# A change to a kernel

A Trainium2 kernel in Tile. Each change is traced through the code before it is run; then its result is given, and at the end why.

## The inputs

From the reference program:

~~~python
kernel_name = 'mk_conv_preact_d2_conv_nchw384_25aa02'
def setup_inputs(seed: int = 0):
    np.random.seed(seed)
    _w = jnp.asarray
    def _rec_inputs():
        import jax
        import jax.numpy as jnp
        _gk = jax.random.key(seed)
        x = -0.0001538 + 1 * jax.random.normal(jax.random.fold_in(_gk, 1), (4, 384, 64, 64), jnp.float32)
        return x
    x = _rec_inputs()
    def _L0_conv_setup():
        import jax, jax.numpy as jnp
        import numpy as np
        DIM = 384
        D_STATE = 16
        D_CONV = 4
        EXPAND = 2
        D_INNER = EXPAND * DIM
        DT_RANK = DIM // 16
        B_SZ, H_SP, W_SP = (4, 64, 64)
        def _silu(v):
            return v * jax.nn.sigmoid(v)
        key = jax.random.key(seed)
        ks = jax.random.split(key, 12)
        s = lambda k, shape, scale: jax.random.normal(k, shape, dtype=jnp.float32) * scale
        x = jax.random.normal(ks[0], (B_SZ, DIM, H_SP, W_SP), dtype=jnp.float32)
        inputs = {'x': x, 'ln_w': jnp.ones((DIM,), jnp.float32), 'ln_b': jnp.zeros((DIM,), jnp.float32), 'in_proj_w': s(ks[1], (2 * D_INNER, DIM), DIM ** (-0.5)), 'conv_w': s(ks[2], (D_INNER, 1, D_CONV), D_CONV ** (-0.5)), 'conv_b': s(ks[3], (D_INNER,), 0.02), 'x_proj_w': s(ks[4], (DT_RANK + 2 * D_STATE, D_INNER), D_INNER ** (-0.5)), 'dt_w': s(ks[5], (D_INNER, DT_RANK), DT_RANK ** (-0.5)), 'dt_b': s(ks[6], (D_INNER,), 0.5) - 4.0, 'A_log': jnp.log(jnp.broadcast_to(jnp.arange(1, D_STATE + 1, dtype=jnp.float32), (D_INNER, D_STATE))), 'D': jnp.ones((D_INNER,), jnp.float32), 'out_proj_w': s(ks[7], (DIM, D_INNER), D_INNER ** (-0.5))}
        return inputs
    _L0_conv_all = _L0_conv_setup()
    _L0_conv_in = {k: v for k, v in _L0_conv_all.items() if k in ('ln_w', 'ln_b', 'in_proj_w', 'conv_w', 'conv_b', 'x_proj_w', 'dt_w', 'dt_b', 'A_log', 'D', 'out_proj_w', )}
    del _L0_conv_all
    def _L1_conv_setup():
        import jax, jax.numpy as jnp
        import numpy as np
        K, P, S, HEADS = (3, 1, 2, 12)
        key = jax.random.key(seed)
        ks = jax.random.split(key, 6)
        B, C, H, W = (8, 384, 64, 64)
        k4h = K ** 4 * HEADS
        return {'x': jax.random.normal(ks[0], (B, C, H, W), jnp.float32), 'attn_w': jax.random.normal(ks[1], (k4h, C), jnp.float32) * 0.02, 'attn_b': jnp.zeros((k4h,), jnp.float32), 'conv_w': jax.random.normal(ks[2], (K * K * C, C), jnp.float32) * np.sqrt(2.0 / (K * K * C)), 'proj_w': jax.random.normal(ks[3], (C, C), jnp.float32) * 0.02, 'proj_b': jnp.zeros((C,), jnp.float32)}
    _L1_conv_all = _L1_conv_setup()
    _L1_conv_in = {k: v for k, v in _L1_conv_all.items() if k in ('attn_w', 'attn_b', 'conv_w', 'proj_w', 'proj_b', )}
    del _L1_conv_all
    return {
        "x": x,
        "L0_conv_ln_w": _L0_conv_in["ln_w"],
        "L0_conv_ln_b": _L0_conv_in["ln_b"],
        "L0_conv_in_proj_w": _L0_conv_in["in_proj_w"],
        "L0_conv_conv_w": _L0_conv_in["conv_w"],
        "L0_conv_conv_b": _L0_conv_in["conv_b"],
        "L0_conv_x_proj_w": _L0_conv_in["x_proj_w"],
        "L0_conv_dt_w": _L0_conv_in["dt_w"],
        "L0_conv_dt_b": _L0_conv_in["dt_b"],
        "L0_conv_A_log": _L0_conv_in["A_log"],
        "L0_conv_D": _L0_conv_in["D"],
        "L0_conv_out_proj_w": _L0_conv_in["out_proj_w"],
        "L1_conv_attn_w": _L1_conv_in["attn_w"],
        "L1_conv_attn_b": _L1_conv_in["attn_b"],
        "L1_conv_conv_w": _L1_conv_in["conv_w"],
        "L1_conv_proj_w": _L1_conv_in["proj_w"],
        "L1_conv_proj_b": _L1_conv_in["proj_b"],
    }
~~~

## The kernel

This version passes the check below. Parts that the changes do not touch are left out, as marked.

~~~python
import concourse.bass as bass
import concourse.tile as tile
from concourse import mybir
from concourse._compat import with_exitstack
F32 = mybir.dt.float32
AF = mybir.ActivationFunctionType
ALU = mybir.AluOpType
AX = mybir.AxisListType
P = 128
C = 384
NCB = C // P
DI = 768
NJ = DI // P
NS = 16
RK = 24
KC = 4
TM = 241
CG = 32
NQ = DI // CG
NG = NS // 4
# ... lines 21 to 81 stand in the diff
    lnb = load("lnb", [P, NCB])
    win = load("win", [P, NCB, 2 * DI])
    cw = load("cw", [P, NJ, KC])
# ... lines 85 to 93 stand in the diff
    wout = load("wout", [P, NJ, NCB, P])
    cdiag = wp.tile([P, NJ, KC, P], F32, tag="cdiag", name="cdiag")
# ... lines 96 to 324 stand in the diff
    B, _, H, W = out.shape
    NR = 4
    NW = W // 2
    NT = H // (2 * NR)
    ROWS = 2 * NR + 1
    NA = HEADS * KK * KK
    NH = NA // 2
    scale = float(HD) ** -0.5
    _, ident, _, _ = consts
    wp = ctx.enter_context(tc.tile_pool(name="wp1", bufs=1))
    io = ctx.enter_context(tc.tile_pool(name="io1", bufs=2))
    act = ctx.enter_context(tc.tile_pool(name="act1", bufs=2))
    pa = ctx.enter_context(tc.tile_pool(name="pa", bufs=1, space=bass.MemoryType.PSUM))
    pv = ctx.enter_context(tc.tile_pool(name="pv", bufs=2, space=bass.MemoryType.PSUM))
    pt = ctx.enter_context(tc.tile_pool(name="pt", bufs=2, space=bass.MemoryType.PSUM))
    po = ctx.enter_context(tc.tile_pool(name="po", bufs=2, space=bass.MemoryType.PSUM))
    def load(name, shape):
        t = wp.tile(shape, F32, tag=name, name=name)
        nc.sync.dma_start(t, w[name])
        return t
    wa = load("wa", [P, NCB, NA])
    ab = load("ab", [1, NA])
    wv = load("wv", [P, NCB, KK, C])
    wpr = load("wpr", [P, NCB, NCB, P])
    pb = load("pb", [P, NCB])
    ones = wp.tile([1, P], F32, tag="ones", name="ones")
    nc.gpsimd.memset(ones, 1.0)
    nc.vector.tensor_scalar_mul(wa, wa, 0.25)
    carry = None
    for b in range(B):
        for t in range(NT):
            first, last = t == 0, t == NT - 1
            lo = 1 if first else 0
            xr = io.tile([P, NCB, ROWS, W], F32, tag="xr", name="xr")
            for cb in range(NCB):
                nc.sync.dma_start(
                    xr[:, cb, lo:, :],
                    x1[b, :, (2 * NR * t + lo - 1) * W : (2 * NR * t + ROWS - 1) * W].rearrange(
                        "(p cb) (r w) -> p cb r w", cb=NCB, w=W
                    )[:, cb],
                )
            xp = act.tile([P, 3, NCB, ROWS, NW], F32, tag="xp", name="xp")
            nc.gpsimd.memset(xp[:, 0, :, :, 0:1], 0.0)
            if first:
                nc.gpsimd.memset(xp[:, :, :, 0, :], 0.0)
            for kj in range(3):
                j0 = 1 if kj == 0 else 0
                w0 = 2 * j0 + kj - 1
                for odd in range(2):
                    r0 = 1 if odd else 2 * lo
                    i0 = NR + 1 if odd else lo
                    i1 = ROWS if odd else NR + 1
                    nc.scalar.activation(
                        xp[:, kj, :, i0:i1, j0:],
                        xr[:, :, r0:ROWS:2, w0 : W - 2 + kj : 2],
                        AF.Identity,
                        bias=bi1[:, b : b + 1],
                        scale=sc1[:, b : b + 1],
                    )
            xf = xp.rearrange("p kj cb r w -> p kj cb (r w)")
            def pixel(q):
                ki, kj = divmod(q, 3)
                row = (0, NR + 1, 1)[ki]
                return xf[:, kj, :, row * NW : (row + NR) * NW]
            t2 = act.tile([P, NCB, NR * NW], F32, tag="t2", name="t2")
            t3 = act.tile([P, NCB, NR * NW], F32, tag="t3", name="t3")
            nc.vector.tensor_add(t2, pixel(4), pixel(5))
            nc.vector.tensor_add(t3, pixel(7), pixel(8))
            nc.vector.tensor_add(t2, t2, t3)
            psa = pa.tile([P, 2, 512], F32, tag="psa", name="psa")
            for h in range(2):
                nc.tensor.matmul(
                    psa[:, h, :NH], ones, ab[:, h * NH : (h + 1) * NH], start=True, stop=False
                )
                for cb in range(NCB):
                    nc.tensor.matmul(
                        psa[:, h, :NH],
                        t2[:, cb, :],
                        wa[:, cb, h * NH : (h + 1) * NH],
                        start=False,
                        stop=(cb == NCB - 1),
                    )
            at = act.tile([P, 2, NH // KK, KK], F32, tag="at", name="at")
            mx = act.tile([P, 2, NH // KK], F32, tag="mx", name="mx")
            for h in range(2):
                logits = psa[:, h, :NH].rearrange("p (a q) -> p a q", q=KK)
                nc.vector.reduce_max(mx[:, h, :], logits, AX.X)
                nc.vector.tensor_sub(
                    at[:, h], logits, mx[:, h, :].unsqueeze(2).to_broadcast([P, NH // KK, KK])
                )
            nc.scalar.activation(at, at, AF.Exp, scale=scale)
            rs = act.tile([P, 2, NH // KK], F32, tag="rs", name="rs1")
            nc.vector.reduce_sum(rs, at, AX.X)
            nc.vector.reciprocal(rs, rs)
            nc.vector.tensor_mul(at, at, rs.unsqueeze(3).to_broadcast([P, 2, NH // KK, KK]))
            a4 = at.rearrange("p h a q -> p (h a q)").rearrange("p (n o q) -> p n o q", n=HEADS, q=KK)
            acc = act.tile([P, KK, C], F32, tag="acc", name="acc")
            for q in range(KK):
                pix = pixel(q)
                psv = pv.tile([P, C], F32, tag="psv", name="psv")
# ... lines 425 to 432 left out
                prod = acc if q == 0 else act.tile([P, KK, C], F32, tag="prod", name="prod", bufs=3)
                nc.vector.tensor_mul(
                    prod.rearrange("p o (n d) -> p n o d", d=HD),
                    a4[:, :, :, q : q + 1].to_broadcast([P, HEADS, KK, HD]),
                    psv.rearrange("p (n d) -> p n d", d=HD).unsqueeze(2).to_broadcast([P, HEADS, KK, HD]),
# ... lines 438 to 442 left out
            if first:
# ... lines 444 to 447 left out
            for o in range(KK):
                ki, kj = divmod(o, 3)
                pst = pt.tile([P, NCB, P], F32, tag="pst", name="pst")
                for cb in range(NCB):
                    nc.tensor.transpose(pst[:, cb, :], acc[:, o, cb * P : (cb + 1) * P], ident)
                dst = fold[:, :, ki : ki + 2 * NR - 1 : 2, kj : kj + W - 1 : 2]
                nc.vector.tensor_add(dst, dst, pst.rearrange("p cb (r w) -> p cb r w", w=NW))
            carry = fold
            ot = io.tile([P, NCB, ROWS, W], F32, tag="ot", name="ot")
            spans = [(lo, 2 * NR)] + ([(2 * NR, ROWS)] if last else [])
            for r0, r1 in spans:
                n = (r1 - r0) * W
                for cb in range(NCB):
                    pso = po.tile([P, 512], F32, tag="pso", name="pso")
                    for cc in range(NCB):
                        nc.tensor.matmul(
                            pso[:, :n],
                            wpr[:, cc, cb, :],
                            fold[:, cc, r0:r1, 1 : W + 1],
                            start=(cc == 0),
                            stop=(cc == NCB - 1),
                        )
                    nc.vector.scalar_tensor_tensor(
                        ot[:, cb, r0:r1, :],
                        pso[:, :n].rearrange("p (r w) -> p r w", w=W),
                        pb[:, cb : cb + 1],
                        xr[:, cb, r0:r1, :],
                        ALU.add,
                        ALU.add,
                    )
            hi = spans[-1][1]
            y0 = 2 * NR * t - 1
            for cb in range(NCB):
                nc.sync.dma_start(
                    out[b].rearrange("(p cb) h w -> p cb h w", cb=NCB)[:, cb, y0 + lo : y0 + hi, :],
                    ot[:, cb, lo:hi, :],
                )
@with_exitstack
def layers(ctx, tc, w, out):
    nc = tc.nc
    x = w["x"]
    B, _, H, W = x.shape
    dram = ctx.enter_context(tc.tile_pool(name="dram", bufs=1, space=bass.MemoryType.DRAM))
    cp = ctx.enter_context(tc.tile_pool(name="cp", bufs=1))
    x1 = dram.tile([B, C, H * W], F32, tag="x1", name="x1")
    blk12 = cp.tile([P, P], F32, tag="blk12", name="blk12")
    nc.sync.dma_start(blk12, w["blk12"])
    ident = cp.tile([P, P], F32, tag="ident", name="ident")
    nc.sync.dma_start(ident, w["ident"])
    eps = cp.tile([P, 1], F32, tag="eps", name="eps")
    nc.gpsimd.memset(eps, 1e-5)
    one = cp.tile([P, 1], F32, tag="one", name="one")
    nc.gpsimd.memset(one, 1.0)
    sc1 = cp.tile([P, B], F32, tag="sc1", name="sc1")
    bi1 = cp.tile([P, B], F32, tag="bi1", name="bi1")
    consts = (blk12, ident, eps, one)
    mamba_layer(tc, x.rearrange("b c h w -> b c (h w)"), w, x1, sc1, bi1, consts)
    outlook_layer(tc, x1, w, out, sc1, bi1, consts)
def layouts(inputs):
    import numpy as np
    g = {k: np.asarray(v) for k, v in inputs.items()}
    c = np.ascontiguousarray
    def inner(v):
        v = v.reshape(NJ, P, *v.shape[1:])
        return c(np.swapaxes(v, 0, 1))
    a = {}
    a["x"] = c(g["x"])
    a["lnw"] = c(g["L0_conv_ln_w"].reshape(P, NCB))
    a["lnb"] = c(g["L0_conv_ln_b"].reshape(P, NCB))
    a["win"] = c(g["L0_conv_in_proj_w"].T.reshape(P, NCB, 2 * DI))
    a["cw"] = inner(g["L0_conv_conv_w"].reshape(DI, KC))
    a["cbias"] = inner(g["L0_conv_conv_b"])
    wx = g["L0_conv_x_proj_w"]
    a["wx"] = inner(np.concatenate([wx[RK:], wx[:RK]], 0).T)
    a["wdt"] = c(g["L0_conv_dt_w"].T)
    a["dtb"] = inner(g["L0_conv_dt_b"])
    a["alog"] = c(
        g["L0_conv_A_log"].reshape(NQ, CG, NG, 4).transpose(3, 1, 0, 2).reshape(P, NQ, NG)
    )
    a["dvec"] = inner(g["L0_conv_D"])
    a["wout"] = c(inner(g["L0_conv_out_proj_w"].T).reshape(P, NJ, P, NCB).transpose(0, 1, 3, 2))
    a["wa"] = c(g["L1_conv_attn_w"].T.reshape(P, NCB, -1))
    a["ab"] = c(g["L1_conv_attn_b"].reshape(1, -1))
    a["wv"] = c(g["L1_conv_conv_w"].reshape(KK, C, C).transpose(2, 0, 1).reshape(P, NCB, KK, C))
    wpr = g["L1_conv_proj_w"].T.reshape(NCB, P, P, NCB)
    a["wpr"] = c(wpr.transpose(1, 0, 3, 2))
    a["pb"] = c(g["L1_conv_proj_b"].reshape(P, NCB))
    f = np.float32
    a["ident"] = np.eye(P, dtype=f)
    a["avg"] = np.full((P, P), 1.0 / C, f)
# ... lines 538 to 546 stand in the diff
    import concourse.bacc as bacc
    from concourse.bass_utils import run_bass_kernel_spmd
    arrays = {f"in_{k}": v for k, v in layouts(inputs).items()}
    nc = bacc.Bacc("TRN2", target_bir_lowering=False, num_devices=1)
    w = {
        k[3:]: nc.dram_tensor(k, v.shape, F32, kind="ExternalInput").ap() for k, v in arrays.items()
    }
    out = nc.dram_tensor("out", arrays["in_x"].shape, F32, kind="ExternalOutput").ap()
    with tile.TileContext(nc) as tc:
        layers(tc, w, out)
    r = run_bass_kernel_spmd(nc, [arrays], core_ids=[0])
    return r.results[0]["out"]
~~~

## The check

Each version is built for the chip and then run in the instruction-level simulator with its race detector on. The run must end, and the outputs must be finite and agree with the reference within bounds. A version can fail by a data race, a semaphore race, a deadlock, NaN or inf, wrong values, a read of memory that it has not written, or a refusal by the build. The simulator fills memory that was never written with NaN and refuses most reads of bytes that still belong to an earlier tile. Tile gives a tile its slot at its first write; tiles of one tag take their slots in the order in which the code first writes them, while other ready work may be reordered; a deadlock over slots is found when the kernel is built. The race detector takes semaphore waits and drains, with what follows from them, as order. Queue order serves between TensorE's matmuls and transposes, except in the row-tile case below; on another engine it does not order a compute instruction's write after an earlier compute instruction's read, whatever the distance. It also counts as data races, when nothing orders them, two engines on one PSUM bank and 32-partition quadrant, reads included; two matmuls from different row tiles of one tiling mode into one bank and quadrant; and two Pool instructions in which different Q7 cores both read or both write the same 16 partitions, the cores being counted from each operand's start partition. A wait on an engine's compute instruction covers its earlier compute instructions. Most reads of SBUF or PSUM bytes last written under another tensor's name are refused, padding included.

## Change 1, to the kernel above

~~~diff
--- before.py
+++ after.py
@@ -21,61 +21,82 @@
 HEADS = 12
 HD = C // HEADS
 KK = 9
-def group_norm_coeffs(nc, small, psum, blk12, eps, mv, sc, bi):
+class InOrder:
+    def __init__(self, tc, engine):
+        self.tc = tc
+        self.engine = engine
+    def __getattr__(self, name):
+        issue = getattr(self.engine, name)
+        def call(*args, **kwargs):
+            return self.tc.keep_in_program_order(issue(*args, **kwargs))
+        return call
+def group_norm_coeffs(pe, ve, gp, small, psum, blk12, mhalf, mv, sc, bi):
     pm = psum.tile([P, 2, TM], F32, tag="mm", name="pm")
     for cb in range(NCB):
-        nc.tensor.matmul(pm[:, 0, 0:1], blk12, mv[:, cb, 0:1], start=(cb == 0), stop=(cb == NCB - 1))
+        pe.matmul(pm[:, 0, 0:1], blk12, mv[:, cb, 0:1], start=(cb == 0), stop=(cb == NCB - 1))
     mg = small.tile([P, 1], F32, tag="mg", name="mg")
-    nc.vector.tensor_copy(mg, pm[:, 0, 0:1])
+    ve.tensor_copy(mg, pm[:, 0, 0:1])
     dev = small.tile([P, NCB], F32, tag="dev", name="dev")
-    nc.vector.tensor_scalar(dev, mv[:, :, 0], mg, None, ALU.subtract)
-    nc.vector.tensor_mul(dev, dev, dev)
-    nc.vector.tensor_add(dev, dev, mv[:, :, 1])
+    ve.tensor_scalar(dev, mv[:, :, 0], mg, None, ALU.subtract)
+    ve.tensor_mul(dev, dev, dev)
+    ve.tensor_add(dev, dev, mv[:, :, 1])
     pv = psum.tile([P, 2, TM], F32, tag="mm", name="pv")
     for cb in range(NCB):
-        nc.tensor.matmul(pv[:, 0, 0:1], blk12, dev[:, cb : cb + 1], start=(cb == 0), stop=(cb == NCB - 1))
-    sd = small.tile([P, 1], F32, tag="sd", name="sd")
-    nc.scalar.activation(sd, pv[:, 0, 0:1], AF.Sqrt, bias=eps)
-    nc.vector.reciprocal(sc, sd)
-    nc.vector.scalar_tensor_tensor(bi, mg, -1.0, sc, ALU.mult, ALU.mult)
+        pe.matmul(pv[:, 0, 0:1], blk12, dev[:, cb : cb + 1], start=(cb == 0), stop=(cb == NCB - 1))
+    ve.tensor_scalar_add(sc, pv[:, 0, 0:1], 1e-5)
+    gp.tensor_tensor(sc, sc, mhalf, ALU.pow)
+    ve.scalar_tensor_tensor(bi, mg, -1.0, sc, ALU.mult, ALU.mult)
 @with_exitstack
 def mamba_layer(ctx, tc, x, w, x1, sc1, bi1, consts):
     nc = tc.nc
     B, _, L = x.shape
     blk12, ident, eps, one = consts
+    pe, ve, ae, gp, sp = (
+        InOrder(tc, e) for e in (nc.tensor, nc.vector, nc.scalar, nc.gpsimd, nc.sync)
+    )
     wp = ctx.enter_context(tc.tile_pool(name="wp", bufs=1))
     small = ctx.enter_context(tc.tile_pool(name="small", bufs=2))
-    io = ctx.enter_context(tc.tile_pool(name="io", bufs=4))
+    io = ctx.enter_context(tc.tile_pool(name="io", bufs=3))
     front = ctx.enter_context(tc.tile_pool(name="front", bufs=1))
     cross = ctx.enter_context(tc.tile_pool(name="cross", bufs=2))
     rep = ctx.enter_context(tc.tile_pool(name="rep", bufs=3))
     scan = ctx.enter_context(tc.tile_pool(name="scan", bufs=5))
     dram = ctx.enter_context(tc.tile_pool(name="dscr", bufs=3, space=bass.MemoryType.DRAM))
     pmm = ctx.enter_context(tc.tile_pool(name="pmm", bufs=2, space=bass.MemoryType.PSUM))
-    prx = ctx.enter_context(tc.tile_pool(name="prx", bufs=1, space=bass.MemoryType.PSUM))
+    pbb = ctx.enter_context(tc.tile_pool(name="pbb", bufs=1, space=bass.MemoryType.PSUM))
     pda = ctx.enter_context(tc.tile_pool(name="pda", bufs=1, space=bass.MemoryType.PSUM))
     py = ctx.enter_context(tc.tile_pool(name="py", bufs=1, space=bass.MemoryType.PSUM))
-    def load(name, shape, engine=nc.sync):
+    def load(name, shape):
         t = wp.tile(shape, F32, tag=name, name=name)
-        engine.dma_start(t, w[name])
+        sp.dma_start(t, w[name])
         return t
+    mhalf = wp.tile([P, 1], F32, tag="mhalf", name="mhalf")
+    gp.memset(mhalf, -0.5)
+    XT = 256
+    NX = L // XT
     coeffs = {}
-    XT = 256
-    def x_stats(b):
-        st = small.tile([P, NCB, L // XT, 6], F32, tag="xst", name="xst", bufs=1)
-        for i in range(L // XT):
-            xs = io.tile([P, NCB, XT], F32, tag="xt", name="xs")
-            nc.sync.dma_start(xs, x[b, :, i * XT : (i + 1) * XT].rearrange("(p cb) l -> p cb l", cb=NCB))
-            for cb in range(NCB):
-                nc.vector.bn_stats(st[:, cb, i, :], xs[:, cb, :])
+    xstats = {}
+    def x_load(b, i):
+        if i == 0:
+            xstats[b] = small.tile([P, NCB, NX, 6], F32, tag="xst", name="xst", bufs=1)
+        xs = io.tile([P, NCB, XT], F32, tag="xt", name="xs")
+        sp.dma_start(xs, x[b, :, i * XT : (i + 1) * XT].rearrange("(p cb) l -> p cb l", cb=NCB))
+        return xs
+    def x_stat(b, i, xs):
+        st = xstats[b]
+        for cb in range(NCB):
+            ve.bn_stats(st[:, cb, i, :], xs[:, cb, :])
+    def x_coeffs(b):
         mv = small.tile([P, NCB, 2], F32, tag="mv", name="mv")
         for cb in range(NCB):
-            nc.vector.bn_aggr(mv[:, cb, :], st[:, cb].rearrange("p a s -> p (a s)"))
+            ve.bn_aggr(mv[:, cb, :], xstats[b][:, cb].rearrange("p a s -> p (a s)"))
         sc = small.tile([P, 1], F32, tag="sc0", name="sc0")
         bi = small.tile([P, 1], F32, tag="bi0", name="bi0")
-        group_norm_coeffs(nc, small, pmm, blk12, eps, mv, sc, bi)
+        group_norm_coeffs(pe, ve, gp, small, pmm, blk12, mhalf, mv, sc, bi)
         coeffs[b] = (sc, bi)
-    x_stats(0)
+    for i in range(NX):
+        x_stat(0, i, x_load(0, i))
+    x_coeffs(0)
     avg = load("avg", [P, P])
     onesc = load("onesc", [P, 1])
     lnw = load("lnw", [P, NCB])
@@ -85,9 +106,8 @@
     cbias = load("cbias", [P, NJ])
     wx = load("wx", [P, NJ, 2 * NS + RK])
     wdt = wp.tile([2 * NS + RK, DI], F32, tag="wdt", name="wdt")
-    nc.sync.dma_start(wdt[2 * NS :, :], w["wdt"])
+    sp.dma_start(wdt[2 * NS :, :], w["wdt"])
     dtb = load("dtb", [P, NJ])
-    erep = load("erep", [P, 4, P])
     ssum = load("ssum", [P, CG])
     alog = load("alog", [P, NQ, NG])
     dvec = load("dvec", [P, NJ])
@@ -96,229 +116,370 @@
     ddiag = wp.tile([P, NJ, P], F32, tag="ddiag", name="ddiag")
     for j in range(NJ):
         for k in range(KC):
-            nc.gpsimd.tensor_scalar(cdiag[:, j, k, :], ident, cw[:, j, k : k + 1], None, ALU.mult)
-        nc.gpsimd.tensor_scalar(ddiag[:, j, :], ident, dvec[:, j : j + 1], None, ALU.mult)
+            gp.tensor_scalar(cdiag[:, j, k, :], ident, cw[:, j, k : k + 1], None, ALU.mult)
+        gp.tensor_scalar(ddiag[:, j, :], ident, dvec[:, j : j + 1], None, ALU.mult)
     aneg = wp.tile([P, NQ, NG], F32, tag="aneg", name="aneg")
-    nc.scalar.activation(aneg, alog, AF.Exp)
-    nc.vector.tensor_scalar_mul(aneg, aneg, -1.0)
-    mhalf = wp.tile([P, 1], F32, tag="mhalf", name="mhalf")
-    nc.gpsimd.memset(mhalf, -0.5)
+    ae.activation(aneg, alog, AF.Exp)
+    ve.tensor_scalar_mul(aneg, aneg, -1.0)
+    chunks = [(b, ci, t0, min(TM, L - t0)) for b in range(B) for ci, t0 in enumerate(range(0, L, TM))]
+    NC = -(-L // TM)
+    NU = NQ // 2
     halo = {}
-    def front_part(b, t0, t):
-        sc, bi = coeffs[b]
-        xt = io.tile([P, NCB, XT], F32, tag="xt", name="xt")
-        nc.sync.dma_start(xt[:, :, :t], x[b, :, t0 : t0 + t].rearrange("(p cb) l -> p cb l", cb=NCB))
-        u = front.tile([P, NCB, TM], F32, tag="u", name="u")
-        nc.scalar.activation(u[:, :, :t], xt[:, :, :t], AF.Identity, bias=bi, scale=sc)
-        ps = pmm.tile([P, 2, TM], F32, tag="mm", name="ps_ln")
+    class Chunk:
+        pass
+    live = {}
+    def f_load(c):
+        c.xt = io.tile([P, NCB, XT], F32, tag="xt", name="xt")
+        sp.dma_start(
+            c.xt[:, :, : c.t], x[c.b, :, c.t0 : c.t0 + c.t].rearrange("(p cb) l -> p cb l", cb=NCB)
+        )
+    def f_norm(c):
+        t = c.t
+        sc, bi = coeffs[c.b]
+        c.u = u = front.tile([P, NCB, TM], F32, tag="u", name="u")
+        ae.activation(u[:, :, :t], c.xt[:, :, :t], AF.Identity, bias=bi, scale=sc)
+        c.ps = pmm.tile([P, 2, TM], F32, tag="mm", name="ps_ln")
         for cb in range(NCB):
-            nc.tensor.matmul(ps[:, 0, :t], avg, u[:, cb, :t], start=(cb == 0), stop=(cb == NCB - 1))
-        nc.vector.tensor_sub(u[:, :, :t], u[:, :, :t], ps[:, 0:1, :t].to_broadcast([P, NCB, t]))
-        sq = front.tile([P, NCB, TM], F32, tag="sq", name="sq")
-        nc.scalar.activation(sq[:, :, :t], u[:, :, :t], AF.Square)
-        half = (t + 1) // 2
-        spans = [(0, half), (half, t - half)]
+            pe.matmul(c.ps[:, 0, :t], avg, u[:, cb, :t], start=(cb == 0), stop=(cb == NCB - 1))
+    def f_center(c):
+        t, u = c.t, c.u
+        ve.tensor_sub(u[:, :, :t], u[:, :, :t], c.ps[:, 0:1, :t].to_broadcast([P, NCB, t]))
+        c.sq = front.tile([P, NCB, TM], F32, tag="sq", name="sq")
+        ae.activation(c.sq[:, :, :t], u[:, :, :t], AF.Square)
+    def f_var(c):
+        half = (c.t + 1) // 2
+        c.spans = [(0, half), (half, c.t - half)]
         pv = pmm.tile([P, 2, TM], F32, tag="mm", name="ps_var")
-        vs = front.tile([P, 2], F32, tag="vs", name="vs")
-        for i, (k0, n) in enumerate(spans):
+        for i, (k0, n) in enumerate(c.spans):
             for cb in range(NCB):
-                nc.tensor.matmul(
-                    pv[:n, 0, i : i + 1], sq[:, cb, k0 : k0 + n], onesc, start=(cb == 0), stop=(cb == NCB - 1)
-                )
-            nc.vector.tensor_scalar_add(vs[:n, i : i + 1], pv[:n, 0, i : i + 1], 1e-5)
-            nc.gpsimd.tensor_tensor(vs[:n, i : i + 1], vs[:n, i : i + 1], mhalf[:n], ALU.pow)
-        pr = pmm.tile([P, 2, TM], F32, tag="mm", name="ps_rs")
-        for i, (k0, n) in enumerate(spans):
-            nc.tensor.matmul(
-                pr[:, 0, k0 : k0 + n],
-                vs[:n, i : i + 1].to_broadcast([n, P]),
+                pe.matmul(
+                    pv[:n, i, 0:1], c.sq[:, cb, k0 : k0 + n], onesc, start=(cb == 0), stop=(cb == NCB - 1)
+                )
+        c.vs = front.tile([P, 2], F32, tag="vs", name="vs")
+        for i, (k0, n) in enumerate(c.spans):
+            ve.tensor_scalar_add(c.vs[:n, i : i + 1], pv[:n, i, 0:1], 1e-5)
+    def f_root(c):
+        for i, (k0, n) in enumerate(c.spans):
+            gp.tensor_tensor(c.vs[:n, i : i + 1], c.vs[:n, i : i + 1], mhalf[:n], ALU.pow)
+        c.ps = pmm.tile([P, 2, TM], F32, tag="mm", name="ps_rs")
+        for i, (k0, n) in enumerate(c.spans):
+            pe.matmul(
+                c.ps[:, 0, k0 : k0 + n],
+                c.vs[:n, i : i + 1].to_broadcast([n, P]),
                 ident[:n, :n],
                 start=True,
                 stop=True,
             )
-        nc.vector.tensor_mul(u[:, :, :t], u[:, :, :t], pr[:, 0:1, :t].to_broadcast([P, NCB, t]))
+    def f_scale(c):
+        t, u = c.t, c.u
+        ve.tensor_mul(u[:, :, :t], u[:, :, :t], c.ps[:, 0:1, :t].to_broadcast([P, NCB, t]))
         for cb in range(NCB):
-            nc.scalar.activation(
+            ae.activation(
                 u[:, cb, :t], u[:, cb, :t], AF.Identity, bias=lnb[:, cb : cb + 1], scale=lnw[:, cb : cb + 1]
             )
-        def project(jj):
-            pp = pmm.tile([P, 2, TM], F32, tag="mm", name="ps_in")
-            for h in range(2):
-                for cb in range(NCB):
-                    nc.tensor.matmul(
-                        pp[:, h, :t],
-                        win[:, cb, (2 * jj + h) * P : (2 * jj + h + 1) * P],
-                        u[:, cb, :t],
-                        start=(cb == 0),
-                        stop=(cb == NCB - 1),
-                    )
-            return pp
-        xb = front.tile([P, NJ, KC - 1 + TM], F32, tag="xb", name="xb")
-        if t0 == 0:
-            nc.vector.memset(xb[:, :, 0 : KC - 1], 0.0)
-        else:
-            nc.scalar.copy(xb[:, :, 0 : KC - 1], halo[b])
-        for jj in range(NJ // 2):
-            pp = project(jj)
-            nc.scalar.copy(xb[:, 2 * jj : 2 * jj + 2, KC - 1 : KC - 1 + t], pp[:, :, :t])
-        if t0 + t < L:
-            halo[b] = small.tile([P, NJ, KC - 1], F32, tag="halo", name="halo")
-            nc.scalar.copy(halo[b], xb[:, :, t : t + KC - 1])
-        xc = cross.tile([P, NJ, TM], F32, tag="xc", name="xc")
-        for jj in range(NJ // 2):
-            pp = pmm.tile([P, 2, TM], F32, tag="mm", name="ps_cv")
-            for h in range(2):
-                j = 2 * jj + h
-                for k in range(KC):
-                    nc.tensor.matmul(
-                        pp[:, h, :t], cdiag[:, j, k, :], xb[:, j, k : k + t], start=(k == 0), stop=(k == KC - 1)
-                    )
-                nc.scalar.activation(xc[:, j, :t], pp[:, h, :t], AF.Identity, bias=cbias[:, j : j + 1])
-        zs = cross.tile([P, NJ, TM], F32, tag="zs", name="zs")
-        for jj in range(NJ // 2):
-            pp = project(NJ // 2 + jj)
-            nc.scalar.copy(zs[:, 2 * jj : 2 * jj + 2, :t], pp[:, :, :t])
-        nc.scalar.activation(xc[:, :, :t], xc[:, :, :t], AF.Silu)
-        nc.scalar.activation(zs[:, :, :t], zs[:, :, :t], AF.Silu)
+    def project(c, jj, dst):
+        t = c.t
+        pp = pmm.tile([P, 2, TM], F32, tag="mm", name="ps_in")
+        for h in range(2):
+            for cb in range(NCB):
+                pe.matmul(
+                    pp[:, h, :t],
+                    win[:, cb, (2 * jj + h) * P : (2 * jj + h + 1) * P],
+                    c.u[:, cb, :t],
+                    start=(cb == 0),
+                    stop=(cb == NCB - 1),
+                )
+        ae.copy(dst, pp[:, :, :t])
+    def f_x(c, jj):
+        t = c.t
+        if jj == 0:
+            c.xb = front.tile([P, NJ, KC - 1 + TM], F32, tag="xb", name="xb")
+            if c.t0 == 0:
+                ve.memset(c.xb[:, :, 0 : KC - 1], 0.0)
+            else:
+                ae.copy(c.xb[:, :, 0 : KC - 1], halo[c.b])
+        project(c, jj, c.xb[:, 2 * jj : 2 * jj + 2, KC - 1 : KC - 1 + t])
+        if jj == NJ // 2 - 1 and c.t0 + t < L:
+            halo[c.b] = small.tile([P, NJ, KC - 1], F32, tag="halo", name="halo")
+            ae.copy(halo[c.b], c.xb[:, :, t : t + KC - 1])
+    def f_conv(c, jj):
+        t = c.t
+        if jj == 0:
+            c.xc = cross.tile([P, NJ, TM], F32, tag="xc", name="xc", bufs=3)
+        pp = pmm.tile([P, 2, TM], F32, tag="mm", name="ps_cv")
+        for h in range(2):
+            j = 2 * jj + h
+            for k in range(KC):
+                pe.matmul(
+                    pp[:, h, :t], cdiag[:, j, k, :], c.xb[:, j, k : k + t], start=(k == 0), stop=(k == KC - 1)
+                )
+        for h in range(2):
+            j = 2 * jj + h
+            ae.activation(c.xc[:, j, :t], pp[:, h, :t], AF.Identity, bias=cbias[:, j : j + 1])
+    def f_z(c, jj):
+        if jj == 0:
+            c.zs = cross.tile([P, NJ, TM], F32, tag="zs", name="zs", bufs=3)
+        project(c, NJ // 2 + jj, c.zs[:, 2 * jj : 2 * jj + 2, : c.t])
+    def f_gates(c):
+        t = c.t
+        ae.activation(c.xc[:, :, :t], c.xc[:, :, :t], AF.Silu)
+        ae.activation(c.zs[:, :, :t], c.zs[:, :, :t], AF.Silu)
+    def f_bc(c):
+        t = c.t
         px = pmm.tile([P, 2, TM], F32, tag="mm", name="ps_xd")
         for j in range(NJ):
-            nc.tensor.matmul(
-                px[: 2 * NS + RK, 0, :t], wx[:, j, :], xc[:, j, :t], start=(j == 0), stop=(j == NJ - 1)
+            pe.matmul(
+                px[: 2 * NS + RK, 0, :t], wx[:, j, :], c.xc[:, j, :t], start=(j == 0), stop=(j == NJ - 1)
             )
-        xd = front.tile([2 * NS + RK, TM], F32, tag="xd", name="xd", bufs=2)
-        nc.scalar.copy(xd[:, :t], px[: 2 * NS + RK, 0, :t])
+        c.xd = front.tile([2 * NS + RK, TM], F32, tag="xd", name="xd")
+        ae.copy(c.xd[:, :t], px[: 2 * NS + RK, 0, :t])
         bcd = dram.tile([2, NG, 4, TM], F32, tag="bcd", name="bcd")
-        nc.sync.dma_start(bcd[:, :, :, :t].rearrange("k g r t -> (k g r) t"), xd[: 2 * NS, :t])
-        bc = []
-        for k in range(2):
-            m = cross.tile([P, NG, TM], F32, tag=f"bc{k}", name=f"bc{k}")
-            for r in range(4):
-                nc.sync.dma_start(
-                    m[CG * r : CG * (r + 1), :, :t], bcd[k, :, r, :t].unsqueeze(0).to_broadcast([CG, NG, t])
-                )
-            bc.append(m)
-        dt = front.tile([P, NJ, TM], F32, tag="dt", name="dt")
+        sp.dma_start(bcd[:, :, :, :t].rearrange("k g r t -> (k g r) t"), c.xd[: 2 * NS, :t])
+        c.bcd = bcd
+    def f_dt(c):
+        t = c.t
+        c.dt = front.tile([P, NJ, TM], F32, tag="dt", name="dt")
         for jj in range(NJ // 2):
             pp = pmm.tile([P, 2, TM], F32, tag="mm", name="ps_dt")
             for h in range(2):
                 j = 2 * jj + h
-                nc.tensor.matmul(
-                    pp[:, h, :t], wdt[2 * NS :, j * P : (j + 1) * P], xd[2 * NS :, :t], start=True, stop=True
-                )
-                nc.scalar.activation(dt[:, j, :t], pp[:, h, :t], AF.Identity, bias=dtb[:, j : j + 1])
-        nc.scalar.activation(dt[:, :, :t], dt[:, :, :t], AF.Softplus)
-        dtx = cross.tile([P, NJ, TM], F32, tag="dtx", name="dtx")
-        nc.vector.tensor_mul(dtx[:, :, :t], dt[:, :, :t], xc[:, :, :t])
-        dtd = dram.tile([NJ, P, TM], F32, tag="dtd", name="dtd")
-        nc.sync.dma_start(dtd[:, :, :t].rearrange("j p t -> p j t"), dt[:, :, :t])
-        dxd = dram.tile([NJ, P, TM], F32, tag="dxd", name="dxd")
-        nc.sync.dma_start(dxd[:, :, :t].rearrange("j p t -> p j t"), dtx[:, :, :t])
-        return xc, zs, dtx, bc, dtd, dxd
+                pe.matmul(
+                    pp[:, h, :t], wdt[2 * NS :, j * P : (j + 1) * P], c.xd[2 * NS :, :t], start=True, stop=True
+                )
+            for h in range(2):
+                j = 2 * jj + h
+                ae.activation(c.dt[:, j, :t], pp[:, h, :t], AF.Identity, bias=dtb[:, j : j + 1])
+        c.bc = []
+        for k in range(2):
+            m = cross.tile([P, NG, TM], F32, tag=f"bc{k}", name=f"bc{k}")
+            for r in range(4):
+                sp.dma_start(
+                    m[CG * r : CG * (r + 1), :, :t], c.bcd[k, :, r, :t].unsqueeze(0).to_broadcast([CG, NG, t])
+                )
+            c.bc.append(m)
+    def f_softplus(c):
+        t = c.t
+        ae.activation(c.dt[:, :, :t], c.dt[:, :, :t], AF.Exp)
+        ae.activation(c.dt[:, :, :t], c.dt[:, :, :t], AF.Ln, bias=1.0)
+        c.dtd = dram.tile([NJ, P, TM], F32, tag="dtd", name="dtd")
+        sp.dma_start(c.dtd[:, :, :t].rearrange("j p t -> p j t"), c.dt[:, :, :t])
+    def f_dtx(c):
+        t = c.t
+        dtx = front.tile([P, NJ, TM], F32, tag="dtx", name="dtx")
+        ve.tensor_mul(dtx[:, :, :t], c.dt[:, :, :t], c.xc[:, :, :t])
+        c.dxd = dram.tile([NJ, P, TM], F32, tag="dxd", name="dxd")
+        sp.dma_start(c.dxd[:, :, :t].rearrange("j p t -> p j t"), dtx[:, :, :t])
+    plan = {
+        0: [f_load],
+        1: [f_norm],
+        2: [f_center],
+        3: [f_var],
+        4: [f_root],
+        5: [f_scale],
+        6: [lambda c: f_x(c, 0)],
+        7: [lambda c: f_x(c, 1)],
+        8: [lambda c: f_x(c, 2)],
+        9: [lambda c: f_conv(c, 0)],
+        10: [lambda c: f_conv(c, 1)],
+        11: [lambda c: f_conv(c, 2)],
+        12: [lambda c: f_z(c, 0)],
+        13: [lambda c: f_z(c, 1)],
+        14: [lambda c: f_z(c, 2), f_gates],
+        15: [f_bc],
+        16: [f_dt],
+        17: [f_softplus, f_dtx],
+    }
+    def front_parts(s):
+        for k in (s // NU + 1, s // NU + 2):
+            if 0 <= k < len(chunks):
+                for part in plan.get(s - NU * (k - 2), []):
+                    if k not in live:
+                        c = live[k] = Chunk()
+                        c.b, c.ci, c.t0, c.t = chunks[k]
+                    part(live[k])
     das = [pda.tile([P, NG * (1 + TM)], F32, tag=f"da{i}", name=f"da{i}") for i in range(2)]
-    turn = [0, None]
+    zeroed = [None, None]
+    bp = pbb.tile([P, 2, TM], F32, tag="bp", name="bp")
+    ND = NG // 2
+    units = {}
     states = {}
-    def scan_part(b, t0, t, parts, st1, ci):
-        xc, zs, dtx, (bb, cc), dtd, dxd = parts
-        seg = 1 + t
-        if turn[1] != t:
-            for d in das:
-                nc.vector.memset(d[:, : NG * seg].rearrange("p (g s) -> p g s", s=seg)[:, :, 0:1], 0.0)
-            turn[1] = t
-        if t0 == 0:
-            states[b] = small.tile([P, NQ, NG], F32, tag="st", name="st")
-            nc.vector.memset(states[b], 0.0)
-        st = states[b]
-        xr = io.tile([P, NCB, XT], F32, tag="xr", name="xr", bufs=2)
-        nc.sync.dma_start(xr[:, :, :t], x[b, :, t0 : t0 + t].rearrange("(p cb) l -> p cb l", cb=NCB))
-        for j in range(NJ):
+    sums = {}
+    class Unit:
+        def __init__(self, n):
+            k, m = divmod(n, NU)
+            self.c = live[k]
+            self.t = self.c.t
+            self.seg = 1 + self.t
+            self.j, h = divmod(m, 2)
+            self.i0 = 2 * h
+            self.q0 = 4 * self.j + self.i0
+            self.first = h == 0
+    def unit(n):
+        if not 0 <= n < NU * len(chunks):
+            return None
+        if n not in units:
+            units[n] = Unit(n)
+        return units[n]
+    def s_fetch(n):
+        u, u2 = unit(n), unit(n + 1)
+        c, t = u.c, u.t
+        u.dtr = u2.dtr = rep.tile([P, 4, TM], F32, tag="dtr", name="dtr")
+        u.dxr = u2.dxr = rep.tile([P, 4, TM], F32, tag="dxr", name="dxr")
+        for m, d in ((u.dxr, c.dxd), (u.dtr, c.dtd)):
+            for r in range(4):
+                sp.dma_start(
+                    m[CG * r : CG * (r + 1), :, :t], d[u.j, :, :t].rearrange("(i c) t -> c i t", c=CG)
+                )
+    def s_inputs(u):
+        c, t = u.c, u.t
+        if c.t0 == 0 and u.q0 == 0:
+            states[c.b] = small.tile([P, NQ, NG], F32, tag="st", name="st")
+            ve.memset(states[c.b], 0.0)
+        u.st = states[c.b]
+        u.h = scan.tile([P, 2 * NG * (1 + TM)], F32, tag="h", name="h")
+        u.h4 = u.h[:, : 2 * NG * u.seg].rearrange("p (k g s) -> p k g s", k=2, g=NG)
+        ae.copy(u.h4[:, :, :, 0:1], u.st[:, u.q0 : u.q0 + 2, :].unsqueeze(3))
+        gp.tensor_mul(
+            u.h4[:, :, ND:, 1:],
+            u.dxr[:, u.i0 : u.i0 + 2, :t].unsqueeze(2).to_broadcast([P, 2, NG - ND, t]),
+            c.bc[0][:, ND:, :t].unsqueeze(1).to_broadcast([P, 2, NG - ND, t]),
+        )
+    def s_inputs2(u):
+        t = u.t
+        ve.tensor_mul(
+            u.h4[:, :, :ND, 1:],
+            u.dxr[:, u.i0 : u.i0 + 2, :t].unsqueeze(2).to_broadcast([P, 2, ND, t]),
+            bp[:, :, :t].unsqueeze(1).to_broadcast([P, 2, ND, t]),
+        )
+    def s_decay(u, k):
+        da, seg = das[k], u.seg
+        if zeroed[k] != seg:
+            ve.memset(da[:, : NG * seg].rearrange("p (g s) -> p g s", s=seg)[:, :, 0:1], 0.0)
+            zeroed[k] = seg
+        for g in range(NG):
+            ae.activation(
+                da[:, g * seg + 1 : (g + 1) * seg],
+                u.dtr[:, u.i0 + k, : u.t],
+                AF.Exp,
+                scale=aneg[:, u.q0 + k, g : g + 1],
+            )
+    def s_scan(u, k):
+        hk = u.h[:, k * NG * u.seg : (k + 1) * NG * u.seg]
+        ve.tensor_tensor_scan(hk, das[k][:, : NG * u.seg], hk, 0.0, ALU.mult, ALU.add)
+    def s_save(u):
+        ae.copy(u.st[:, u.q0 : u.q0 + 2, :].unsqueeze(3), u.h4[:, :, :, u.t : u.t + 1])
+    def s_outputs(u):
+        gp.tensor_mul(
+            u.h4[:, :, :, 1:], u.h4[:, :, :, 1:], u.c.bc[1][:, :, : u.t].unsqueeze(1).to_broadcast([P, 2, NG, u.t])
+        )
+    def s_sum(u):
+        c, t = u.c, u.t
+        if u.first:
             y = py.tile([P, TM], F32, tag="y", name="y")
-            nc.tensor.matmul(y[:, :t], ddiag[:, j, :], xc[:, j, :t], start=True, stop=False, skip_group_check=True)
-            dtr = rep.tile([P, 4, TM], F32, tag="dtr", name="dtr")
-            dxr = rep.tile([P, 4, TM], F32, tag="dxr", name="dxr")
-            for m, d in ((dtr, dtd), (dxr, dxd)):
-                for r in range(4):
-                    nc.sync.dma_start(
-                        m[CG * r : CG * (r + 1), :, :t], d[j, :, :t].rearrange("(i c) t -> c i t", c=CG)
-                    )
-            for i0 in range(0, 4, 2):
-                q0 = 4 * j + i0
-                rx = prx.tile([P, 2, TM], F32, tag="rx", name="rx")
-                for k in range(2):
-                    nc.tensor.matmul(rx[:, k, :t], erep[:, i0 + k, :], dtx[:, j, :t], start=True, stop=True)
-                h = scan.tile([P, 2 * NG * (1 + TM)], F32, tag="h", name="h")
-                h4 = h[:, : 2 * NG * seg].rearrange("p (k g s) -> p k g s", k=2, g=NG)
-                nc.scalar.copy(h4[:, :, :, 0:1], st[:, q0 : q0 + 2, :].unsqueeze(3))
-                nd = NG // 2
-                nc.gpsimd.tensor_mul(
-                    h4[:, :, nd:, 1:],
-                    dxr[:, i0 : i0 + 2, :t].unsqueeze(2).to_broadcast([P, 2, NG - nd, t]),
-                    bb[:, nd:, :t].unsqueeze(1).to_broadcast([P, 2, NG - nd, t]),
-                )
-                nc.vector.tensor_mul(
-                    h4[:, :, :nd, 1:],
-                    rx[:, :, :t].unsqueeze(2).to_broadcast([P, 2, nd, t]),
-                    bb[:, :nd, :t].unsqueeze(1).to_broadcast([P, 2, nd, t]),
-                )
-                for k in range(2):
-                    da = das[turn[0] % 2]
-                    turn[0] += 1
-                    for g in range(NG):
-                        nc.scalar.activation(
-                            da[:, g * seg + 1 : (g + 1) * seg],
-                            dtr[:, i0 + k, :t],
-                            AF.Exp,
-                            scale=aneg[:, q0 + k, g : g + 1],
-                        )
-                    hk = h[:, k * NG * seg : (k + 1) * NG * seg]
-                    nc.vector.tensor_tensor_scan(hk, da[:, : NG * seg], hk, 0.0, ALU.mult, ALU.add)
-                nc.scalar.copy(st[:, q0 : q0 + 2, :].unsqueeze(3), h4[:, :, :, t : t + 1])
-                nc.gpsimd.tensor_mul(
-                    h4[:, :, :, 1:], h4[:, :, :, 1:], cc[:, :, :t].unsqueeze(1).to_broadcast([P, 2, NG, t])
-                )
-                for g in range(NG):
-                    for k in range(2):
-                        i = i0 + k
-                        nc.tensor.matmul(
-                            y[CG * i : CG * (i + 1), :t],
-                            ssum,
-                            h4[:, k, g, 1:],
-                            start=False,
-                            stop=(g == NG - 1),
-                            skip_group_check=True,
-                        )
-            nc.vector.tensor_mul(zs[:, j, :t], y[:, :t], zs[:, j, :t])
-        for c0 in range(0, NCB, 2):
-            n = min(2, NCB - c0)
-            po = pmm.tile([P, 2, TM], F32, tag="mm", name="ps_out")
-            for i in range(n):
-                for j in range(NJ):
-                    nc.tensor.matmul(
-                        po[:, i, :t], wout[:, j, c0 + i, :], zs[:, j, :t], start=(j == 0), stop=(j == NJ - 1)
-                    )
-            nc.vector.tensor_add(xr[:, c0 : c0 + n, :t], xr[:, c0 : c0 + n, :t], po[:, :n, :t])
+            sums[0] = y
+            pe.matmul(y[:, :t], ddiag[:, u.j, :], c.xc[:, u.j, :t], start=True, stop=False, skip_group_check=True)
+        y = sums[0]
+        for g in range(NG):
+            for k in range(2):
+                i = u.i0 + k
+                pe.matmul(
+                    y[CG * i : CG * (i + 1), :t],
+                    ssum,
+                    u.h4[:, k, g, 1:],
+                    start=False,
+                    stop=(g == NG - 1),
+                    skip_group_check=True,
+                )
+        u.y = y
+    def s_gate(u):
+        c, t = u.c, u.t
+        ve.tensor_mul(c.zs[:, u.j, :t], u.y[:, :t], c.zs[:, u.j, :t])
+    st1 = {}
+    def e_load(c):
+        c.xr = io.tile([P, NCB, XT], F32, tag="xr", name="xr", bufs=2)
+        sp.dma_start(
+            c.xr[:, :, : c.t], x[c.b, :, c.t0 : c.t0 + c.t].rearrange("(p cb) l -> p cb l", cb=NCB)
+        )
+    def e_project(c, c0):
+        t = c.t
+        n = min(2, NCB - c0)
+        po = pmm.tile([P, 2, TM], F32, tag="mm", name="ps_out")
+        for i in range(n):
+            for j in range(NJ):
+                pe.matmul(
+                    po[:, i, :t], wout[:, j, c0 + i, :], c.zs[:, j, :t], start=(j == 0), stop=(j == NJ - 1)
+                )
+        c.po = po
+    def e_add(c, c0):
+        t = c.t
+        n = min(2, NCB - c0)
+        ve.tensor_add(c.xr[:, c0 : c0 + n, :t], c.xr[:, c0 : c0 + n, :t], c.po[:, :n, :t])
+    def e_store(c):
+        t = c.t
+        if c.ci == 0:
+            st1[c.b] = small.tile([P, NCB, NC, 6], F32, tag="st1", name="st1")
         for cb in range(NCB):
-            nc.vector.bn_stats(st1[:, cb, ci, :], xr[:, cb, :t])
-        nc.sync.dma_start(x1[b, :, t0 : t0 + t].rearrange("(p cb) l -> p cb l", cb=NCB), xr[:, :, :t])
-    chunks = [(t0, min(TM, L - t0)) for t0 in range(0, L, TM)]
-    steps = [(b, ci, *c) for b in range(B) for ci, c in enumerate(chunks)]
-    st1 = None
-    parts = front_part(0, *chunks[0])
-    for i, (b, ci, t0, t) in enumerate(steps):
-        if ci == 0:
-            st1 = small.tile([P, NCB, len(chunks), 6], F32, tag="st1", name="st1", bufs=1)
-        if ci == 1 and b + 1 < B:
-            x_stats(b + 1)
-        following = None
-        if i + 1 < len(steps):
-            nb, _, n0, n = steps[i + 1]
-            following = front_part(nb, n0, n)
-        scan_part(b, t0, t, parts, st1, ci)
-        parts = following
-        if t0 + t == L:
+            ve.bn_stats(st1[c.b][:, cb, c.ci, :], c.xr[:, cb, :t])
+        sp.dma_start(x1[c.b, :, c.t0 : c.t0 + t].rearrange("(p cb) l -> p cb l", cb=NCB), c.xr[:, :, :t])
+        if c.t0 + t == L:
+            b = c.b
             mv = small.tile([P, NCB, 2], F32, tag="mv", name="mv1")
             for cb in range(NCB):
-                nc.vector.bn_aggr(mv[:, cb, :], st1[:, cb].rearrange("p a s -> p (a s)"))
-            group_norm_coeffs(nc, small, pmm, blk12, eps, mv, sc1[:, b : b + 1], bi1[:, b : b + 1])
+                ve.bn_aggr(mv[:, cb, :], st1[b][:, cb].rearrange("p a s -> p (a s)"))
+            group_norm_coeffs(pe, ve, gp, small, pmm, blk12, mhalf, mv, sc1[:, b : b + 1], bi1[:, b : b + 1])
+    pending = {}
+    last = NU * len(chunks)
+    for s in range(-2 * NU, last + NU):
+        k, m = divmod(s, NU)
+        if 0 <= k < len(chunks) and m == 2:
+            e_load(live[k])
+        if m % 2 == 0 and unit(s + 4) is not None:
+            s_fetch(s + 4)
+        if (u := unit(s + 1)) is not None:
+            s_inputs2(u)
+        if m == NU - 2 and 0 <= k + 1 < len(chunks):
+            c = live[k + 1]
+            ae.copy(bp[:, :, : c.t], c.bc[0][:, :ND, : c.t])
+        if (u := unit(s - 3)) is not None and not u.first:
+            s_gate(u)
+        for i in range(2):
+            if (u := unit(s)) is not None:
+                s_scan(u, i)
+                if i == 1:
+                    s_save(u)
+            if (u := unit(s + 1)) is not None:
+                s_decay(u, i)
+        if (u := unit(s - 1)) is not None:
+            s_outputs(u)
+        if (u := unit(s + 2)) is not None:
+            s_inputs(u)
+        u = unit(s - 2)
+        if u is not None and not u.first:
+            s_sum(u)
+        front_parts(s)
+        e = k - 1
+        if 0 <= e < len(chunks):
+            c = live[e]
+            if m == 4:
+                e_project(c, 0)
+            if m == 5:
+                e_add(c, 0)
+                e_project(c, 2)
+            if m == 6:
+                e_add(c, 2)
+                e_store(c)
+        if u is not None and u.first:
+            s_sum(u)
+        if 0 <= k < len(chunks):
+            b, ci = chunks[k][:2]
+            if b + 1 < B:
+                if ci < NX // 2:
+                    if m in (1, 7):
+                        pending[b + 1] = x_load(b + 1, 2 * ci + m // 7)
+                    if m in (4, 10):
+                        x_stat(b + 1, 2 * ci + m // 10, pending[b + 1])
+                elif ci == NX // 2 and m == 0:
+                    x_coeffs(b + 1)
 @with_exitstack
 def outlook_layer(ctx, tc, x1, w, out, sc1, bi1, consts):
     nc = tc.nc
@@ -538,9 +699,6 @@
     a["blk12"] = np.kron(np.eye(P // 4, dtype=f), np.full((4, 4), 1.0 / 12.0, f)).astype(f)
     a["onesc"] = np.full((P, 1), 1.0 / C, f)
     r = np.arange(P)
-    a["erep"] = c(
-        np.stack([(r[:, None] == CG * i + r[None, :] % CG).astype(f) for i in range(4)], 1)
-    )
     a["ssum"] = (r[:, None] % CG == np.arange(CG)[None, :]).astype(f)
     return a
 def kernel(**inputs):
~~~

### Trace

1. Hunks in order.
- `InOrder` wraps each engine and passes every issued instruction to `tc.keep_in_program_order`. `group_norm_coeffs` drops `sd` and the Sqrt for an add on VectorE and a `pow` on Pool with `mhalf`.
- Pools: `io` goes from 4 to 3 buffers; `prx` is replaced by `pbb`. `front` stays at `bufs=1`.
- `x_stats` splits into `x_load`, `x_stat`, `x_coeffs`; `erep` goes, in `layouts` too.
- `front_part` becomes stages `f_load` to `f_dtx`, spread by `plan` over keys 0 to 17. `xc` and `zs` get 3 buffers; `dtx` moves to `front`; `xd` falls to 1.
- `scan_part` becomes `s_*` stages on units, with `bp` in PSUM replacing `rx`; the output becomes `e_*` stages; one loop over `s` drives them all.

2. PSUM space. With NG = 16/4 = 4, a `da` tile is 4 * 242 * 4 = 3872 bytes, two banks, and there are two tags: 4 banks. `mm` is 2 * 241 * 4 = 1928 bytes, one bank, two buffers: 2. `bp` takes 1 and `y` 1. The total is 8, exactly what the chip has. Nothing spills.

3. Operands of the new norm. `ve.tensor_scalar_add(sc, pv[:, 0, 0:1], 1e-5)` reads PSUM on VectorE, and `gp.tensor_tensor(sc, sc, mhalf, ALU.pow)` has SBUF operands only; the Trainium skill's PSUM page bars Pool from PSUM, and none is involved here. `mhalf` is written by `gp.memset(mhalf, -0.5)` before `x_coeffs(0)`. The result is (var + 1e-5)^-0.5, as before.

4. Loop arithmetic. L = 4096 and TM = 241 give 17 chunks per image, the last of 4096 - 3856 = 240. NU = 12. With s = 12q + m, `front_parts` visits k = q+1 with key 12 + m, then k = q+2 with key m. So one step runs late stages of one chunk and then early stages of the next. Every `front` tile, having a single slot, is to be checked for its last reader standing before the next chunk's first write in the code; where it does not, a circle is possible.

5. `sq`, `vs`: written at keys 2 and 3, read by 3 and 4. `xb`: written from key 6, read through key 11. `xd`: keys 15 and 16. `dt`: keys 16 and 17; `dtx`: key 17. Each of these lives less than 12 keys, so the next chunk's copy begins after the last read was issued.

6. `u` is the remaining one. It is first written in `f_norm`, `ae.activation(u[:, :, :t], c.xt[:, :, :t], AF.Identity, bias=bi, scale=sc)`, at key 1. Its last reader is `project`, called by `f_z(c, 2)`, at key 14: `c.u[:, cb, :t]` is the moving operand. The span from 1 to 14 is 13 keys, one more than NU = 12. Does the next `u` therefore get requested too early?

7. By hand, first trips. At s = -24, q = -2 and m = 0: chunk 0 gets key 0. At s = -23 chunk 0 gets key 1, and u0 takes the only slot of tag `u`. At s = -12 chunk 0 has key 12 (`f_z(c, 0)`) and chunk 1 has key 0. At s = -11, q = -1 and m = 1: chunk 0 has key -11 + 24 = 13, `f_z(c, 1)`; then chunk 1 has key -11 + 12 = 1, `f_norm`, which asks for u1. At s = -10 chunk 0 has key 14, `f_z(c, 2)`, whose six matmuls read u0. So u1's first write stands in the code ahead of u0's last reads.

8. Can the scheduler escape by issuing chunk 0's key 14 before u1? u1 gets its slot only once u0 is released, and the release depends on all of u0's accessors, the six matmuls included. Those write `ps_in`, a tile of tag `mm`. In the code the preceding `mm` tile is chunk 1's `ps_ln`, `c.ps = pmm.tile([P, 2, TM], F32, tag="mm", name="ps_ln")` in `f_norm`; its first write is `pe.matmul(c.ps[:, 0, :t], avg, u[:, cb, :t], ...)`, which reads u1.

Tiles of one tag are first written in code order. Hence: the `ps_in` matmuls of `f_z(0, 2)` follow the `ps_ln` matmul of chunk 1; that matmul needs u1; u1 needs the slot of u0; the slot needs the `ps_in` matmuls. The circle closes. Having two `mm` buffers does not break it, since the order of first writes, not the count, binds.

9. The wrapper adds a second chain. If `keep_in_program_order` holds each engine to code order, as its name says, chunk 1's `ps_ln` matmuls precede the `ps_in` matmuls on TensorE anyway. The circle of step 8 stands without the wrapper, so it does not rest on that method's unseen body.

10. A middle trip and the last. At chunk k the same occurs at s = 12k - 11 and 12k - 10 whenever chunk k+1 exists, across image boundaries too, as `chunks` is one list. Only the final chunk has no successor. The first occurrence is in the prologue, before any scan.

11. Other places, briefly. `bp`: copied at m = 10 for chunk k+1 after `s_inputs2` of unit 11, and read from m = 11 by unit 0 of the new chunk; for chunk 0 the copy falls at s = -2. `c.bc[0]` is loaded at s = 12k - 8, ahead of that copy. `s_fetch(s + 4)` at s = -4 reads `dxd` and `dtd`, stored at s = -7. These are sound.

12. `mm` at m = 4 to 6: `ps_rs` and the first `ps_out` hold both buffers until m = 5, where `f_scale` and then `e_add(c, 0)` read them ahead of `e_project(c, 2)`; `f_x(c, 0)` at m = 6 finds the slot left by `ps_rs`. `y` with one buffer: `s_gate` of the second half-unit precedes `s_sum` of the next first half-unit in the same step. Neither tag closes a circle of its own.

13. Weighing. Numbers, reads and space show no fault in the parts traced. The slot of `u` is certain on every schedule: a life of 13 steps, one buffer, a period of 12. The forecast is a deadlock over slots, found when the kernel is built, with u1's activation at s = -11 waiting for a release that chunk 0's last `f_z` at s = -10 must give.

Verdict before the run: it deadlocks (chance of passing: 4 in 100).

### Result

The version deadlocked.

~~~text
DeadlockException: Deadlock detected!
Tile u_389 (needed by I-390, InstActivation from kernel.py::31) is waiting for a slot of tag 'u' (without tag= or offset=, a tile's tag is its name) of pool 'front' (bufs=1); all of that tag's slots are held by u_280.
If the tiles on a line above must be live at the same time, raise bufs= for their tag or give some of them another tag.
  line 713, in kernel: with tile.TileContext(nc) as tc:
~~~

## Trying a fix

Steps 6 to 8 found it: u_389 is chunk 1's `u`, needed by activation I-390 in `f_norm`, and u_280 is chunk 0's, holding the only slot of tag `u` in `front` (bufs=1). Issuing `f_norm` at key 2, after the older chunk's key 14, supplies the order without more SBUF.

~~~diff
--- before.py
+++ after.py
@@ -272,6 +272,5 @@
     plan = {
         0: [f_load],
-        1: [f_norm],
-        2: [f_center],
+        2: [f_norm, f_center],
         3: [f_var],
         4: [f_root],
~~~

`front_parts` issues the older chunk's key 14 before the newer chunk's key 2, so the last `project` reads of `u` precede its next first write in the code. `xt` lives one step longer: it and one `xs` make two of three slots. The `mm` tiles keep at most two pending, and no space is added. The other single-slot tags show no overlap on recount; the remaining risk is a race or wrong value that the build failure hid. Chance of passing: 85 in 100.

The patched version passed the check.

The pass confirms that moving `f_norm` to key 2 removes the circle, with the race detector and the values clean; the patched version was not run on a chip. It cures the fault. The life of `u` now equals NU = 12, and only the order of `k` in `front_parts` keeps the last reads ahead. Given up is the step between `f_norm` and `f_center`, in which VectorE had other work issued before `f_center`.

## Why change 1 failed

The deciding rules are the given one, that tiles of one tag are first written in code order, and Tile's release of a slot only after all accessors of its tile. Before the change, `front_part` issued all its reads of `u` before its next call, so one buffer was enough.

On a chip. The build stops while the instructions are being ordered, so no program exists and nothing reaches a chip.

The trace in hindsight. Steps 6 to 8 decided it. The count of 17 chunks with a last of 240, the 8 PSUM banks, the six matmuls in `project`, and s = -11 and s = -10 all hold.

One clause of step 12 is a guess: "finds the slot left by `ps_rs`". The second `ps_out` is first written before that `ps_in`, so the slot of the first `ps_out`, read by `e_add(c, 0)`, is the likelier one; either way one slot is free.

Step 9 left the body of `keep_in_program_order` unseen and rightly did not rest on it. The pass of the patched version shows no fault in `mm`, `y` and `bp` under this check.

To carry over. When a kernel's stages are spread over a software pipeline, count for each tag with one tile a chunk the steps from first write to last read against its number of buffers times the steps between successive chunks. If the life is longer, or equal with the newer chunk's stage issued first in the shared step, check whether the late reads depend on the tile that waits for the slot, be it through another tag's first-write order, through an engine kept in program order or through the data. Such a dependence closes a circle.
